# Order of the group products and the per-tile transform in the TensorE stream of the message-passing layers

A Trainium2 kernel in raw Bass, reviewed for correctness before it was run.

## The reference

~~~python
import numpy as np
import jax
import jax.numpy as jnp
def _softmax(x, axis=-1):
    return jax.nn.softmax(x, axis=axis)
def _gelu(x):
    return jax.nn.gelu(x, approximate=True)
def _silu(x):
    return jax.nn.silu(x)
def _sigmoid(x):
    return jax.nn.sigmoid(x)
def _layernorm(x, axis=-1, eps=1e-05):
    m = jnp.mean(x, axis=axis, keepdims=True)
    v = jnp.var(x, axis=axis, keepdims=True)
    return (x - m) / jnp.sqrt(v + eps)
def _scatter_add(tgt, idx, src, axis=0):
    return tgt.at[idx].add(src)
def _segment_sum(src, seg, n):
    return jax.ops.segment_sum(src, seg, n)
kernel_name = 'mk_gnn_ffn_d1_gnn_r8_6d8924'
def setup_inputs(seed: int=0):
    np.random.seed(seed)
    _w = jnp.asarray
    def _rec_inputs():
        import jax
        import jax.numpy as jnp
        _gk = jax.random.key(seed)
        x = -0.0003713 + 1 * jax.random.normal(jax.random.fold_in(_gk, 1), (6250, 256), jnp.float32)
        src = jax.random.randint(jax.random.fold_in(_gk, 2), (200000,), 0, 6250, jnp.int32)
        dst = jax.random.randint(jax.random.fold_in(_gk, 3), (200000,), 0, 6250, jnp.int32)
        _o = jnp.argsort(dst, stable=True)
        src = src[_o]
        dst = dst[_o]
        edge_type_8 = jax.random.randint(jax.random.fold_in(_gk, 12), (200000,), 0, 8, jnp.int32)
        return (x, src, dst, edge_type_8)
    x, src, dst, edge_type_8 = _rec_inputs()
    def _L0_gnn_setup():
        import jax, jax.numpy as jnp
        import numpy as np
        N, E, D, R, L = (6250, 31250, 256, 8, 3)
        key = jax.random.key(seed)
        k = jax.random.split(key, 7)
        scale = 1.0 / np.sqrt(D)
        x = jax.random.normal(k[0], (N, D), dtype=jnp.float32)
        edge_index = jax.random.randint(k[1], (2, E), 0, N, dtype=jnp.int64)
        edge_type = jax.random.randint(k[2], (E,), 0, R, dtype=jnp.int64)
        W_rel = jax.random.normal(k[3], (L, R, D, D), dtype=jnp.float32) * scale
        W_root = jax.random.normal(k[4], (L, D, D), dtype=jnp.float32) * scale
        bias = jax.random.normal(k[5], (L, D), dtype=jnp.float32) * 0.02
        return {'x': x, 'edge_index': edge_index, 'edge_type': edge_type, 'W_rel': W_rel, 'W_root': W_root, 'bias': bias}
    _L0_gnn_all = _L0_gnn_setup()
    _L0_gnn_in = {k: v for k, v in _L0_gnn_all.items() if k in ('W_rel', 'W_root', 'bias')}
    del _L0_gnn_all
    def _L0_ffn_setup():
        import jax, jax.numpy as jnp
        import numpy as np
        EPS = 1e-08
        key = jax.random.key(seed)
        kx, kw, kb = jax.random.split(key, 3)
        B, S, K, N = (64, 512, 256, 256)
        x = jax.random.normal(kx, (B, S, K), dtype=jnp.float32)
        bound_w = np.sqrt(6.0 / K) / np.sqrt(1.0 + 5.0)
        weight = jax.random.uniform(kw, (N, K), dtype=jnp.float32, minval=-bound_w, maxval=bound_w)
        bound_b = 1.0 / np.sqrt(K)
        bias = jax.random.uniform(kb, (N,), dtype=jnp.float32, minval=-bound_b, maxval=bound_b)
        return {'x': x, 'weight': weight, 'bias': bias}
    _L0_ffn_all = _L0_ffn_setup()
    _L0_ffn_in = {k: v for k, v in _L0_ffn_all.items() if k in ('weight', 'bias')}
    del _L0_ffn_all
    return {'x': x, 'src': src, 'dst': dst, 'edge_type_8': edge_type_8, 'L0_gnn_W_rel': _L0_gnn_in['W_rel'], 'L0_gnn_W_root': _L0_gnn_in['W_root'], 'L0_gnn_bias': _L0_gnn_in['bias'], 'L0_ffn_weight': _L0_ffn_in['weight'], 'L0_ffn_bias': _L0_ffn_in['bias']}
def reference(x, src, dst, edge_type_8, L0_gnn_W_rel, L0_gnn_W_root, L0_gnn_bias, L0_ffn_weight, L0_ffn_bias):
    import jax
    import jax.numpy as jnp
    def _L0_gnn_ref(x, edge_index, edge_type, W_rel, W_root, bias):
        import jax, jax.numpy as jnp
        import numpy as np
        N, E, D, R, L = (6250, 31250, 256, 8, 3)
        src, dst = (edge_index[0], edge_index[1])
        n_layers = W_rel.shape[0]
        for l in range(n_layers):
            xr = jnp.einsum('nd,rde->rne', x, W_rel[l])
            msg = xr[edge_type, src]
            agg = jax.ops.segment_sum(msg, dst, num_segments=x.shape[0])
            x = jax.nn.relu(agg + x @ W_root[l] + bias[l])
        return x
    def _L0_ffn_ref(x, weight, bias):
        import jax, jax.numpy as jnp
        import numpy as np
        EPS = 1e-08
        orig_shape = x.shape
        K = weight.shape[1]
        xf = x.reshape(-1, K)
        log_x = jnp.log(jnp.abs(xf) + EPS)
        x_sign = jnp.sign(xf)
        log_w = jnp.log(jnp.abs(weight) + EPS)
        w_sign = jnp.sign(weight)
        mx = jnp.max(log_x, axis=-1, keepdims=True)
        mw = jnp.max(log_w, axis=-1, keepdims=True)
        acc = jnp.einsum('mk,nk->mn', jnp.exp(log_x - mx), jnp.exp(log_w - mw))
        log_out = jnp.log(acc) + mx + mw.T
        out_sign = jnp.sign(jnp.einsum('mk,nk->mn', x_sign, w_sign))
        out = out_sign * jnp.exp(log_out) + bias
        return out.reshape(orig_shape[:-1] + (weight.shape[0],))
    edge_index = jnp.stack([src, dst])
    x = x + _L0_gnn_ref(_layernorm(x, axis=-1), edge_index, edge_type_8, L0_gnn_W_rel, L0_gnn_W_root, L0_gnn_bias)
    x = x + _L0_ffn_ref(_layernorm(x, axis=-1)[None], L0_ffn_weight, L0_ffn_bias)[0]
    return x
_drawn_inputs = setup_inputs
def setup_inputs(seed=0):
    import zlib
    import numpy as np
    out = dict(_drawn_inputs(seed))
    spreads = {}
    factors = {'L0_gnn_bias': 8.0, 'L0_ffn_bias': 200.0}
    for name, (base, spread) in spreads.items():
        noise = np.random.default_rng([zlib.crc32(name.encode()), seed]).standard_normal(out[name].shape)
        drawn = base * np.exp(spread * noise) if base else spread * noise
        out[name] = jnp.asarray(drawn.astype(out[name].dtype))
    for name, factor in factors.items():
        out[name] = (out[name] * factor).astype(out[name].dtype)
    return out
~~~

## The kernel before

This version passed the check below.

Parts that the change does not touch are left out, as marked.

~~~python
from contextlib import ExitStack
import concourse.bass as bass
from concourse import mybir
N, D, E, R, L = 6250, 256, 200000, 8, 3
P = 128
P_SHIFT = P.bit_length() - 1
KH = D // P
TILES = -(-N // P)
PAIRS = TILES // 2
LAST_ROWS = N - (TILES - 1) * P
NP_ = TILES * P
CH = 8
GE = CH * P
GROUPS = -(-E // GE)
FULL = E // GE
TAIL = E - FULL * GE
TAIL_CH = -(-TAIL // P)
RING = 4
BATCHES = GROUPS // RING
NO_NODE = 1 << 14
XC = 6
XCHUNKS = 8
EDGE_PIECES = 4
LN_EPS = 1e-5
LOG_EPS = 1e-8
assert TILES == XC * XCHUNKS + 1 and XC % 2 == 0 and 0 < TAIL_CH < CH and GROUPS % RING == 0 and TILES % 2 == 1
assert NP_ < NO_NODE and NP_ * R < 1 << 16
def gnn_ffn(nc, x, src, dst, etype, w_rel, w_root, gnn_bias, ffn_w, ffn_b, out):
# ... lines 29 to 31 left out
    ALU = mybir.AluOpType
    ACT = mybir.ActivationFunctionType
    AX = mybir.AxisListType.X
    ds = bass.ds
    tables = [nc.dram_tensor(f"message_table{i}", [NP_ * R, D], fp32, kind="Internal").ap() for i in range(2)]
    span_dram = nc.dram_tensor("group_span", [2, GROUPS], fp32, kind="Internal").ap()
    batch_dram = nc.dram_tensor("tile_batches", [1, TILES], i32, kind="Internal").ap()
    tables_by_node = [table.rearrange("(n r) e -> n (r e)", r=R) for table in tables]
    ctx = ExitStack()
    with ctx:
        def sb(name, shape, dt):
            return ctx.enter_context(nc.sbuf_tensor(name, shape, dt))
        def pb(name, shape, dt=fp32):
            return ctx.enter_context(nc.psum_tensor(name, shape, dt))
        def sem(name):
            return ctx.enter_context(nc.semaphore(name))
# ... lines 48 to 56 left out
        ARENA_TILES = -(-(8 * KH * R * D + 16 * KH * P) // (4 * D))
        wrel_sb = sb("wrel_sb", [P, KH, R * D], fp32)
        wroot_sb = sb("wroot_sb", [P, KH, D], fp32)
        bias_cols = sb("bias_cols", [P, L - 1, KH], fp32)
        rows = sb("rows", [P, RING * CH * D], fp32)
        stage = sb("stage", [P, 2, R * D], fp32)
        idx_all = sb("idx_all", [P, (GROUPS + RING) * CH], u16)
        dst_all = sb("dst_all", [P, (GROUPS + 1) * CH], i16)
        dst_mod = sb("dst_mod", [P, (GROUPS + 1) * CH], i16)
        in_first = sb("in_first", [P, GROUPS], fp32)
        in_second = sb("in_second", [P, GROUPS], fp32)
        own_place = sb("own_place", [P, 1], fp32)
        node_iota = sb("node_iota", [P, NP_], i16)
        idx_ring = sb("idx_ring", [P, RING, CH], u32)
        onehot = sb("onehot", [P, 2, CH, P], fp32)
        xT = sb("xT", [P, KH, P], fp32)
        xn = sb("xn", [P, 2, D], fp32)
# ... lines 74 to 79 left out
        base_row = sb("base_row", [1, GROUPS], i32)
        extra_row = sb("extra_row", [1, GROUPS], i32)
        batch_row = sb("batch_row", [1, TILES + 1], i32)
        wT = sb("wT", [P, KH, D], fp32)
# ... lines 84 to 94 left out
        CW = GROUPS * CH
# ... lines 96 to 170 left out
        lo_ready = sem("lo_ready")
        gathered = [sem(f"gathered{i}") for i in range(RING)]
        rest_gathered = sem("rest_gathered")
        onehot_ready = sem("onehot_ready")
        seg_ready = sem("seg_ready")
        acc_added = sem("acc_added")
        onehot_extra = sem("onehot_extra")
        seg_extra = sem("seg_extra")
        acc_extra = sem("acc_extra")
        group_done = sem("group_done")
        dve_mark, act_mark = sem("dve_mark"), sem("act_mark")
        pool_mark, pe_mark = sem("pool_mark"), sem("pe_mark")
        x1_ready = sem("x1_ready")
        dve_step = sem("dve_step")
# ... lines 185 to 198 left out
        def _(sp):
            def load_rel(l):
                for h in range(KH):
                    sp.dma_start(
                        wrel_sb[:, h, :].rearrange("p (r e) -> p r e", r=R),
                        w_rel[ds(l, 1), :, h * P:(h + 1) * P, :].rearrange("o r p e -> (o p) r e"),
                    ).then_inc(rel_loaded, 16)
            def load_root(l, to, loaded):
                sp.dma_start(to, w_root[ds(l, 1), :, :].rearrange("o (h p) e -> (o p) h e", p=P)).then_inc(loaded, 16)
            sp.dma_start(w_raw, ffn_w.rearrange("(h p) k -> p h k", p=P)).then_inc(ffn_loaded, 16)
            load_rel(0)
            for c, (lo, hi) in enumerate(chunks):
                end = min(hi, TILES - 1)
                sp.dma_start(x_sb[:, lo:end, :], x_full[:, lo:end, :]).then_inc(x_loaded[c], 16)
            sp.wait_ge(pads_set, 1)
            sp.dma_start(x_sb[0:LAST_ROWS, TILES - 1, :], x[(TILES - 1) * P:N, :]).then_inc(x_loaded[-1], 16)
            with nc.allow_non_contiguous_dma(reason="one bias value to a partition, half and layer"):
                sp.dma_start(bias_cols[:, :, :],
                             gnn_bias[0:L - 1, :].rearrange("l (h p) -> p l h", p=P)).then_inc(bias_cols_loaded, 16)
            load_root(1, wroot_sb[:, :, :], root_loaded)
            pieces = [(a * FULL // EDGE_PIECES, (a + 1) * FULL // EDGE_PIECES) for a in range(EDGE_PIECES)]
            for n, (a, b) in enumerate(pieces):
                for m, (to, of) in enumerate(((dst_raw, dst), (src_raw, src), (type_raw, etype))):
                    sp.wait_ge(rel_used, 8 * (3 * n + m + 1))
                    sp.dma_start(to[:, a * CH:b * CH].rearrange("p (g j) -> p g j", j=CH),
                                 of[a * GE:b * GE].rearrange("(g p j) -> p g j", p=P, j=CH)).then_inc(edges_loaded, 16)
            sp.wait_ge(w_lo_ready, KH)
            load_rel(1)
# ... lines 227 to 235 left out
            sp.dma_start(x_sb[0:LAST_ROWS, TILES - 1, :], x[(TILES - 1) * P:N, :]).then_inc(x_reloaded, 16)
            with sp.Fori(0, TILES - 1) as t:
                sp.wait_ge(out_ready, t + 1)
                sp.dma_start(out[ds(t * P, P), :],
                             x_sb[:, ds(t, 1), :].rearrange("p o d -> p (o d)")).then_inc(out_stored, 16)
            sp.wait_ge(out_ready, TILES)
            sp.dma_start(out[(TILES - 1) * P:N, :], x_sb[0:LAST_ROWS, TILES - 1, :]).then_inc(out_stored, 16)
            sp.wait_ge(out_stored, 16 * TILES)
        @block.gpsimd
        def _(pool):
            count = [0]
            def step(ins):
                count[0] += 1
                ins.then_inc(setup, 1)
                pool.wait_ge(setup, count[0])
            step(pool.memset(ident[:, :], 1.0))
            step(pool.affine_select(ident[:, :], ident[:, :], pattern=[[1, P]], compare_op=ALU.is_equal,
                                    fill=0.0, base=0, channel_multiplier=-1))
            pool.tensor_copy(ident_bf[:, :], ident[:, :]).then_inc(ident_ready, 1)
            pad = slice(FULL * CH, CW)
            pool.memset(src_raw[:, pad], 0)
            pool.memset(type_raw[:, pad], 0)
            step(pool.memset(dst_raw[:, pad], NO_NODE))
            full = FULL * GE
            for to, of in ((src_raw, src), (type_raw, etype), (dst_raw, dst)):
                for j in range(TAIL_CH):
                    n = min(P, TAIL - j * P)
                    pool.dma_start(to[0:n, FULL * CH + j:FULL * CH + j + 1],
                                   of[full + j * P:full + j * P + n].unsqueeze(1)).then_inc(tail_loaded, 16)
            half = GROUPS // 2
# ... lines 266 to 271 left out
            step(pool.tensor_copy(tile_end, batch_col))
            step(pool.iota(batch_col, pattern=[[0, 1]], base=2 * RING, channel_multiplier=RING))
            step(pool.tensor_copy(tile_pace, batch_col))
            step(pool.iota(least_place[:, 0:1], pattern=[[0, 1]], base=0, channel_multiplier=1))
            pool.tensor_copy(own_place[:, :], least_place[:, 0:1]).then_inc(iota_ready, 1)
            pool.wait_ge(edges_loaded, 16 * 3 * EDGE_PIECES)
            pool.wait_ge(tail_loaded, 16 * 3 * TAIL_CH)
            step(pool.tensor_scalar(src_raw, src_raw, float(R), None, ALU.mult))
            step(pool.tensor_tensor(src_raw, src_raw, type_raw, ALU.add))
            step(pool.tensor_copy(idx_all[:, 0:CW], src_raw))
            step(pool.tensor_copy(idx_all[:, CW:], idx_all[:, 0:RING * CH]))
            step(pool.tensor_copy(dst_all[:, 0:CW], dst_raw))
            step(pool.tensor_copy(dst_all[:, CW:CW + CH], dst_raw[:, 0:CH]))
            pool.sem_inc(dst_ready, 1)
            step(pool.tensor_copy(idx_ring[:, :, :].rearrange("p i j -> p (i j)"), idx_all[:, 0:RING * CH]))
            half = GROUPS // 2
            pool.wait_ge(span_ready, 1)
# ... lines 289 to 299 left out
            pool.wait_ge(batches_loaded, 16)
            pool.sem_inc(pool_ready, 1)
            pool.sem_inc(group_done, RING)
            for layer in range(L):
                pool.wait_ge(stored[0], 16 * (PAIRS + 1 + TILES * layer))
                if layer == 0:
                    pool.wait_ge(stored[1], 16 * PAIRS)
                pool.sem_inc(pool_mark, 1)
                def gather_batch(b, last=False):
                    for i in range(RING):
                        pool.wait_ge(group_done, layer * GROUPS + b * RING + (i + 1))
                        pool.sem_inc(pool_mark, 1)
                        n = TAIL_CH if last and i == RING - 1 else CH
                        for j in range(n):
                            s = (i * CH + j) * D
                            pool.indirect_dma_start(
                                rows[:, s:s + D], None, tables[layer % 2],
                                bass.IndirectOffsetOnAxis(ap=idx_ring[:, i, j:j + 1], axis=0),
                            ).then_inc(gathered[i] if i < RING - 1 or j < TAIL_CH else rest_gathered, 16)
                with pool.Fori(0, BATCHES - 1) as b:
                    gather_batch(b)
                gather_batch(BATCHES - 1, last=True)
        @block.tensor
        def _(pe):
            def transposes(t, buf, first=False):
                pe.wait_ge(xn_ready, t + 1)
                if not first:
                    pe.wait_ge(hi_ready, t)
                for h in range(KH):
# ... lines 329 to 333 left out
                for b in range(4):
                    pe.wait_ge(rel_used, 4 * t + (b + 1))
                    cols = slice(b * 512, (b + 1) * 512)
                    parts = [(a[:, buf, kh, :], w[:, kh, cols]) for kh in range(KH)
                             for a, w in ((x_hi, w_hi), (x_hi, w_lo), (x_lo, w_hi))]
                    for n, (a, w) in enumerate(parts):
                        last = nc.tensor.matmul(rel[b][:, :], a, w, start=(n == 0), stop=(n == len(parts) - 1))
                    last.then_inc(rel_ready, 1)
            def transposed_sums(layer, t):
                for h in range(KH):
                    if layer == 0:
                        x_tile = x_sb[:, ds(t, 1), :].rearrange("p o (h n) -> p (o h) n", h=KH)
                        for kh in range(KH):
                            nc.tensor.matmul(tr_h[:, h, :], first_wroot[:, kh, h * P:(h + 1) * P], x_tile[:, kh, :],
                                             start=(kh == 0), stop=False)
                    if h == 0:
                        pe.wait_ge(sums_taken, TILES * layer + t + 1)
                        pe.sem_inc(pe_mark, 1)
                    if layer == 0:
                        last = nc.tensor.matmul(tr_h[:, h, :], xn[:, 0, h * P:(h + 1) * P], ident[:, :],
                                                start=False, stop=True)
                    else:
                        last = nc.tensor.transpose(tr_h[:, h, :], xn[:, 0, h * P:(h + 1) * P], ident[:, :])
                return last
            def transform(layer, t):
                transposed_sums(layer, t).then_inc(tr_ready, 1)
                pe.wait_ge(xT_ready, TILES * layer + t + 1)
                for b in range(4):
                    pe.wait_ge(rel_used, 4 * (TILES * (layer + 1) + t) + (b + 1))
                    for kh in range(KH):
                        last = nc.tensor.matmul(rel[b][:, :], xT[:, kh, :], wrel_sb[:, kh, b * 512:(b + 1) * 512],
                                                start=(kh == 0), stop=(kh == KH - 1))
                    last.then_inc(rel_ready, 1)
                pe.wait_ge(root_used, TILES * layer + t + 1)
                for kh in range(KH):
                    last = nc.tensor.matmul(root_ps, xT[:, kh, :], wroot_sb[:, kh, :], start=(kh == 0), stop=(kh == KH - 1))
                last.then_inc(root_ready, 1)
            extras = pe.alloc_register("pe_extras")
            pe.reg_mov(extras, 0)
            def products(i):
                for j in range(CH):
                    s = (i * CH + j) * D
                    last = nc.tensor.matmul(seg[i % 2], onehot[:, i % 2, j, :], rows[:, s:s + D],
                                            start=(j == 0), stop=(j == CH - 1))
                return last
            def batches(layer, t):
                first = pe.value_load(batch_row[0:1, ds(t, 1)], min_val=0, max_val=BATCHES)
                end = pe.value_load(batch_row[0:1, ds(t + 1, 1)], min_val=0, max_val=BATCHES)
                with pe.If(end > first):
                    with pe.Fori(first, end) as b:
                        for i in range(RING):
                            pe.wait_ge(onehot_ready, layer * GROUPS + b * RING + (i + 1))
                            if i < RING - 1:
                                pe.wait_ge(gathered[i], (layer * BATCHES + b + 1) * (16 * CH))
                            else:
                                pe.wait_ge(gathered[i], (layer * BATCHES + b + 1) * (16 * TAIL_CH))
                                pe.sem_inc(pe_mark, 1)
                                with pe.If(b < BATCHES - 1):
                                    pe.wait_ge(rest_gathered, (layer * (BATCHES - 1) + b + 1) * (16 * (CH - TAIL_CH)))
                                    pe.sem_inc(pe_mark, 1)
                            products(i).then_inc(seg_ready, 1)
                            more = pe.value_load(extra_row[0:1, ds(b * RING + i, 1)], min_val=0, max_val=TILES)
                            with pe.If(more > 0):
                                with pe.Fori(0, more):
                                    pe.wait_ge(onehot_extra, pe.snap(extras, min_val=0, max_val=1 << 20) + 1)
                                    products(i).then_inc(seg_extra, 1)
                                    pe.reg_add(extras, extras, 1)
            pe.wait_ge(ident_ready, 1)
            pe.wait_ge(w_ready, 1)
            for m in range(KH):
                for kh in range(KH):
                    nc.tensor.transpose(rel[m][:, kh * P:(kh + 1) * P], w_raw[:, m, kh * P:(kh + 1) * P], ident[:, :])
                    nc.tensor.transpose(rel[2 + m][:, :].bitcast(bf16)[:, kh * P:(kh + 1) * P],
                                        w_sgn[:, m, kh * P:(kh + 1) * P], ident_bf[:, :])
                last = nc.tensor.matmul(root_ps[:, m * P:(m + 1) * P], ones, diag[:, m, :], start=True, stop=True)
            last.then_inc(w_transposed, 1)
            transposes(0, 0, first=True)
            pe.wait_ge(w_lo_ready, KH)
            pe.wait_ge(w_taken, 1)
            with pe.Fori(0, PAIRS) as i:
                transposes(2 * i + 1, 1)
                split_transform(2 * i, 0)
                transposes(2 * i + 2, 0)
                split_transform(2 * i + 1, 1)
            split_transform(TILES - 1, 0)
            pe.wait_ge(pool_ready, 1)
            for layer in range(L - 1):
                batches(layer, 0)
                if layer == 0:
                    pe.wait_ge(first_root_loaded, 16)
                pe.wait_ge(rel_loaded, 32 * (layer + 2))
                pe.wait_ge(root_loaded, 16 * (layer + 1))
                with pe.Fori(1, TILES) as t:
                    batches(layer, t)
                    transform(layer, t - 1)
                transform(layer, TILES - 1)
            with pe.Fori(0, TILES) as t:
                batches(L - 1, t)
                pe.wait_ge(sgn_ready, t + 1)
                for h in range(KH):
                    nc.tensor.transpose(sgn_ps[:, h, :], sgn[:, h * P:(h + 1) * P], ident_bf[:, :])
                pe.wait_ge(mag_ready, t + 1)
                for h in range(KH):
                    last = nc.tensor.transpose(mag_ps[:, h, :], mag[:, h * P:(h + 1) * P], ident[:, :])
                last.then_inc(mag_transposed, 1)
                pe.wait_ge(sgnT_ready, t + 1)
                for h in range(KH):
                    nc.tensor.matmul(lns_sign_ps, sgnT[:, h, :], wsT[:, h, :], start=(h == 0), stop=(h == KH - 1))
                pe.wait_ge(magT_ready, t + 1)
                for h in range(KH):
                    last = nc.tensor.matmul(lns_ps, magT[:, h, :], wT[:, h, :], start=(h == 0), stop=(h == KH - 1))
                last.then_inc(lns_ready, 1)
        @block.scalar
        def _(act):
            def sums_of(t):
                return acc[:, ds(t, 1), :].rearrange("p o d -> p (o d)")
            def seed(T, t):
                act.wait_ge(root_ready, T + 1)
                act.sem_inc(act_mark, 1)
                nc.scalar.copy(sums_of(t), root_ps).then_inc(root_used, 1)
            def store(T, t, buf, table, free):
                if free is not None:
                    act.wait_ge(stored[buf], free)
                for b in range(4):
                    act.wait_ge(rel_ready, 4 * T + (b + 1))
                    nc.scalar.copy(stage[:, buf, b * 512:(b + 1) * 512], rel[b][:, :]).then_inc(rel_used, 1)
                act.wait_ge(rel_used, 4 * (T + 2))
                act.dma_start(tables_by_node[table][ds(t * P, P), :], stage[:, buf, :]).then_inc(stored[buf], 16)
            def deviations(lo, hi):
                return nc.scalar.activation(moments[:, lo:hi, 1:2], moments[:, lo:hi, 1:2], ACT.Sqrt, bias=eps_col[:, :])
            def chunk_deviations(c):
                act.wait_ge(var_ready, c + 1)
                deviations(*chunks[c]).then_inc(std_ready, 1)
            def take(t, buf):
                act.wait_ge(tr_ready, t + 1)
                act.sem_inc(act_mark, 1)
                nc.scalar.copy(x_sb[:, ds(t, 1), :].rearrange("p o d -> p (o d)"), tr)
                nc.scalar.copy(x_hi[:, buf, :, :], tr_h).then_inc(hi_ready, 1)
            def pair(i, ahead=None, first=False):
                take(2 * i + 1, 1)
                if ahead is not None:
                    chunk_deviations(ahead)
                store(2 * i, 2 * i, 0, 0, None if first else 16 * i)
                take(2 * i + 2, 0)
                store(2 * i + 1, 2 * i + 1, 1, 0, None if first else 16 * i)
            act.sem_inc(root_used, 1)
            act.sem_inc(rel_used, 4)
            act.wait_ge(rel_loaded, 32)
            for h in range(KH):
# ... lines 483 to 491 left out
            take(0, 0)
            pair(0, first=True)
            for c in range(XCHUNKS):
                last_pair = (c + 1) * XC // 2 - 1
                with act.Fori(max(c * XC // 2, 1), last_pair) as i:
                    pair(i)
                pair(last_pair, ahead=c + 1 if c + 1 < XCHUNKS else None)
            store(TILES - 1, TILES - 1, 0, 0, 16 * PAIRS)
            act.wait_ge(pool_ready, 1)
            act.wait_ge(bias_cols_loaded, 16)
            for layer in range(L - 1):
                with act.Fori(0, TILES) as t:
                    T = TILES * (layer + 1) + t
                    end = act.value_load(batch_row[0:1, ds(t + 1, 1)], min_val=0, max_val=BATCHES)
                    act.wait_ge(group_done, layer * GROUPS + end * RING + RING)
                    act.sem_inc(act_mark, 1)
                    nc.scalar.copy(xn[:, 0, :], sums_of(t)).then_inc(sums_taken, 1)
                    act.wait_ge(tr_ready, T + 1)
                    act.sem_inc(act_mark, 1)
                    for h in range(KH):
                        last = nc.scalar.activation(xT[:, h, :], tr_h[:, h, :], ACT.Relu,
# ... lines 513 to 515 left out
                    seed(TILES * layer + t, t)
            with act.Fori(0, TILES) as t:
                act.wait_ge(var_ready, t + (XCHUNKS + 1))
                deviations(TILES, TILES + 1).then_inc(std_ready, 1)
# ... lines 520 to 526 left out
        def _(dve):
# ... lines 528 to 530 left out
            def tile_of(t):
                return x_sb[:, ds(t, 1), :].rearrange("p o d -> p (o d)")
            def pair_stats(t, n, k):
                for m in range(n):
                    ins = nc.vector.bn_stats(stats[:, m, :], tile_of(t + m))
                ins.then_inc(stats_ready, 1)
                dve.wait_ge(stats_ready, k + 1)
                dve.sem_inc(dve_mark, 1)
                for m in range(n):
                    ins = nc.vector.bn_aggr(tile_moments[:, m, :], stats[:, m, :])
                ins.then_inc(moments_ready, 1)
                dve.wait_ge(moments_ready, k + 1)
                return nc.vector.tensor_copy(moments[:, ds(t, n), :], tile_moments[:, 0:n, :])
            def inverse(lo, hi):
                return nc.vector.reciprocal(moments[:, lo:hi, 1:2], moments[:, lo:hi, 1:2])
            def norm_tile(t, buf, wait=True):
                if wait:
                    dve.wait_ge(tr_ready, t - 1)
                scalars = moments[:, ds(t, 1), :].rearrange("p o a -> p (o a)")
                nc.vector.tensor_scalar(xn[:, buf, :], tile_of(t), scalars[:, 0:1], scalars[:, 1:2],
                                        ALU.subtract, ALU.mult).then_inc(xn_ready, 1)
# ... lines 552 to 558 left out
            for h in range(KH):
                chained(base, k + 1, nc.vector.tensor_single_scalar(w_sgn[:, h, :], w_raw[:, h, :], 0.0, ALU.is_lt))
                chained(base, k + 2, nc.vector.scalar_tensor_tensor(w_sgn[:, h, :], w_raw[:, h, :], 0.0, w_sgn[:, h, :], ALU.is_gt, ALU.subtract))
                chained(base, k + 3, nc.vector.scalar_tensor_tensor(mag, w_raw[:, h, :], -1.0, w_raw[:, h, :], ALU.mult, ALU.max))
                chained(base, k + 4, nc.vector.tensor_scalar(w_raw[:, h, :], mag, LOG_EPS, None, ALU.add))
                chained(base, k + 5, nc.vector.reduce_max(wmax[:, h:h + 1], w_raw[:, h, :], AX))
                chained(base, k + 6, nc.vector.reciprocal(wmax[:, 2 + h:3 + h], wmax[:, h:h + 1]))
                chained(base, k + 7, nc.vector.tensor_scalar(w_raw[:, h, :], w_raw[:, h, :], wmax[:, 2 + h:3 + h], None, ALU.mult))
                k += 7
            dve.wait_ge(ident_ready, 1)
            for h in range(KH):
                last = nc.vector.tensor_scalar(diag[:, h, :], ident[:, :], wmax[:, h:h + 1], None, ALU.mult)
            last.then_inc(w_ready, 1)
            base += k
# ... lines 573 to 577 left out
            def passes_and_batches():
# ... lines 579 to 584 left out
                nc.vector.tensor_single_scalar(dst_mod[:, :], dst_all[:, :], (P - 1) | NO_NODE, ALU.bitwise_and)
                nc.vector.tensor_copy(extra_row[:, :], greatest[0:1, :])
                nc.vector.tensor_copy(base_row[:, :], least[0:1, :])
                nc.vector.tensor_copy(least_place, least)
                span_link(1, nc.vector.tensor_tensor(narrow, greatest, least, ALU.subtract))
                nc.vector.tensor_single_scalar(extra_row[:, :], extra_row[:, :], P_SHIFT, ALU.arith_shift_right)
                nc.vector.tensor_single_scalar(base_row[:, :], base_row[:, :], P_SHIFT, ALU.arith_shift_right)
                nc.vector.tensor_single_scalar(least_place, least_place, P - 1, ALU.bitwise_and)
                span_link(2, nc.vector.tensor_single_scalar(narrow, narrow, float(P), ALU.is_lt))
                nc.vector.scalar_tensor_tensor(in_first[:, :], least_place, own_place[:, :], narrow, ALU.is_le, ALU.mult)
                nc.vector.scalar_tensor_tensor(in_second[:, :], least_place, own_place[:, :], narrow, ALU.is_gt, ALU.mult)
                span_link(3, nc.vector.tensor_tensor(extra_row[:, :], extra_row[:, :], base_row[:, :], ALU.subtract))
                span_link(4, nc.vector.tensor_single_scalar(extra_row[:, :], extra_row[:, :], 1.0, ALU.add))
                nc.vector.scalar_tensor_tensor(extra_row[:, :], narrow[0:1, :], 0.0, extra_row[:, :], ALU.is_equal, ALU.mult)
                span_link(5, nc.vector.scalar_tensor_tensor(least_by_tile, least[0:TILES, :], tile_end, group_no, ALU.is_lt, ALU.mult))
                span_link(6, nc.vector.reduce_max(need, least_by_tile, AX))
                span_link(7, nc.vector.tensor_scalar(need, need, tile_pace, float(GROUPS), ALU.max, ALU.min))
                span_link(8, nc.vector.tensor_scalar(batch_col, need, float(RING - 1), None, ALU.add))
                nc.vector.tensor_single_scalar(batch_col, batch_col, RING.bit_length() - 1, ALU.arith_shift_right).then_inc(batches_ready, 1)
            def keep_low(t, buf):
                dve.wait_ge(hi_ready, t + 1)
                nc.vector.tensor_tensor(x_lo[:, buf, :, :].rearrange("p h n -> p (h n)"), tile_of(t),
                                        x_hi[:, buf, :, :].bitcast(fp32).rearrange("p h n -> p (h n)"),
                                        ALU.subtract).then_inc(lo_ready, 1)
            def pair(i, ahead=None, first=False, stats_ahead=True):
                norm_tile(2 * i + 1, 1, wait=not first)
                keep_low(2 * i, 0)
                if stats_ahead:
                    last = pair_stats(2 * i + XC, 2, i + XC // 2)
                if ahead is not None:
                    if ahead == XCHUNKS - 1:
                        last = pair_stats(TILES - 1, 1, PAIRS)
                    last.then_inc(var_ready, 1)
                    invert_chunk(ahead)
                norm_tile(2 * i + 2, 0, wait=not first)
                keep_low(2 * i + 1, 1)
            def invert_chunk(c):
# ... lines 622 to 628 left out
            dve.wait_ge(x_loaded[0], 16)
            with dve.Fori(0, XC // 2 - 1) as i:
                pair_stats(2 * i, 2, i)
            pair_stats(XC - 2, 2, XC // 2 - 1).then_inc(var_ready, 1)
            invert_chunk(0)
            norm_tile(0, 0, wait=False)
            dve.wait_ge(x_loaded[1], 16)
            pair(0, first=True)
            for c in range(XCHUNKS):
                more = c + 1 < XCHUNKS
                if c > 0 and more:
                    dve.wait_ge(x_loaded[c + 1], 32 if c + 1 == XCHUNKS - 1 else 16)
                last_pair = (c + 1) * XC // 2 - 1
                if not more:
                    passes_and_batches()
                with dve.Fori(max(c * XC // 2, 1), last_pair) as i:
                    pair(i, stats_ahead=more)
                pair(last_pair, ahead=c + 1 if more else None, stats_ahead=more)
                if c == 1:
                    group_spans()
# ... lines 649 to 651 left out
            dve.wait_ge(pool_ready, 1)
            extras = dve.alloc_register("dve_extras")
            dve.reg_mov(extras, 0)
            def make_onehot(buf, nodes, of, g):
                return nc.vector.tensor_tensor(
                    onehot[:, buf, :, :],
                    nodes.unsqueeze(1).to_broadcast([P, CH, P]),
                    of[:, ds(g * CH, CH)].unsqueeze(2).to_broadcast([P, CH, P]), ALU.is_equal)
            def onehot_by_place(buf, g):
                return make_onehot(buf, node_iota[:, 0:P], dst_mod, g)
            def onehot_in_tile(buf, tile, g):
                return make_onehot(buf, node_iota[:, ds(tile * P, P)], dst_all, g)
            def sums_of(tile):
                return acc[:, ds(tile, 1), :].rearrange("p o d -> p (o d)")
            def add_where(buf, tile, mask, g):
                return nc.vector.scalar_tensor_tensor(sums_of(tile), seg[buf], mask[:, ds(g, 1)], sums_of(tile),
                                                      ALU.mult, ALU.add)
            def base_of(g):
                return dve.value_load(base_row[0:1, ds(g, 1)], min_val=0, max_val=TILES - 1)
            def batch(layer, b):
                for i in range(RING):
                    g = b * RING + i
                    q = layer * GROUPS + g
                    onehot_by_place((i + 1) % 2, g + 1).then_inc(onehot_ready, 1)
                    first = base_of(g)
                    dve.wait_ge(seg_ready, q + 1)
                    dve.sem_inc(dve_mark, 1)
                    add_where(i % 2, first, in_first, g)
                    add_where(i % 2, first + 1, in_second, g).then_inc(acc_added, 1)
                    dve.wait_ge(acc_added, q + 1)
                    dve.sem_inc(dve_mark, 1)
                    more = dve.value_load(extra_row[0:1, ds(g, 1)], min_val=0, max_val=TILES)
                    with dve.If(more > 0):
                        with dve.Fori(0, more) as k:
                            tile = nc.s_assert_within(first + k, 0, TILES - 1, skip_runtime_bounds_check_because="the group's greatest destination lies in the last of these tiles")
                            done = dve.snap(extras, min_val=0, max_val=1 << 20)
                            onehot_in_tile(i % 2, tile, g).then_inc(onehot_extra, 1)
                            dve.wait_ge(seg_extra, done + 1)
                            dve.sem_inc(dve_mark, 1)
                            nc.vector.tensor_tensor(sums_of(tile), sums_of(tile), seg[i % 2], ALU.add).then_inc(acc_extra, 1)
                            dve.wait_ge(acc_extra, done + 1)
                            dve.reg_add(extras, extras, 1)
                    nc.vector.tensor_copy(idx_ring[:, i, :], idx_all[:, ds((g + RING) * CH, CH)]).then_inc(group_done, 1)
            onehot_by_place(0, 0).then_inc(onehot_ready, 1)
            dve.wait_ge(acc_cleared, 1)
            with dve.Fori(0, L - 1) as layer:
                dve.wait_ge(root_used, TILES * layer + 1)
                dve.sem_inc(dve_mark, 1)
                with dve.Fori(0, BATCHES) as b:
                    batch(layer, b)
            dve.wait_ge(root_used, TILES * (L - 1) + 1)
            dve.wait_ge(x_reloaded, 32)
            dve.wait_ge(biases_loaded, 32)
            with dve.Fori(0, TILES) as t:
                start = dve.value_load(batch_row[0:1, ds(t, 1)], min_val=0, max_val=BATCHES)
                end = dve.value_load(batch_row[0:1, ds(t + 1, 1)], min_val=0, max_val=BATCHES)
                with dve.If(end > start):
                    with dve.Fori(start, end) as b:
                        batch(L - 1, b)
                c = base + t * 8
                chained(c, 1, nc.vector.tensor_tensor(x1, sums_of(t), bias_bc, ALU.add))
# ... lines 713 to 715 left out
                dve.wait_ge(stats_ready, PAIRS + 2 + t)
                dve.sem_inc(dve_mark, 1)
                nc.vector.bn_aggr(moments[:, TILES, :], stats[:, 0, :]).then_inc(var_ready, 1)
                dve.wait_ge(std_ready, t + (XCHUNKS + 1))
# ... lines 720 to 724 left out
                chained(c, 2, nc.vector.scalar_tensor_tensor(mag, xn[:, 0, :], -1.0, xn[:, 0, :], ALU.mult, ALU.max))
                chained(c, 3, nc.vector.tensor_scalar(mag, mag, LOG_EPS, None, ALU.add))
                chained(c, 4, nc.vector.reduce_max(mmax[:, 0:1], mag, AX))
                chained(c, 5, nc.vector.reciprocal(mmax[:, 1:2], mmax[:, 0:1]))
                nc.vector.tensor_scalar(mag, mag, mmax[:, 1:2], None, ALU.mult).then_inc(mag_ready, 1)
                chained(c, 6, nc.vector.tensor_tensor(x1, x1, fbias_bc, ALU.add))
                dve.wait_ge(mag_transposed, t + 1)
# ... lines 732 to 738 left out
_INS = ["x", "src", "dst", "edge_type_8", "L0_gnn_W_rel", "L0_gnn_W_root", "L0_gnn_bias", "L0_ffn_weight", "L0_ffn_bias"]
_OUTS = [((N, D), "float32")]
def kernel(**inputs):
    import numpy as _np
    import concourse.bacc as _bacc
    from concourse import mybir as _mybir
    from concourse.bass_utils import run_bass_kernel_spmd as _run
    nc = _bacc.Bacc("TRN2", target_bir_lowering=False, num_devices=1)
    arrays, args = {}, []
    for name in _INS:
        a = _np.ascontiguousarray(inputs[name])
        arrays[f"in_{name}_dram"] = a
        args.append(nc.dram_tensor(f"in_{name}_dram", a.shape, _mybir.dt.from_np(a.dtype), kind="ExternalInput").ap())
    for i, (shape, dtype) in enumerate(_OUTS):
        dt = _mybir.dt.from_np(_np.dtype(dtype))
        args.append(nc.dram_tensor(f"out_{i}_dram", shape, dt, kind="ExternalOutput").ap())
# ... lines 755 to 759 left out
~~~

## The change

In the first two GNN layers, the TensorE loop used to run all of tile t's edge batches and then the transform of tile t-1. The new version peels the first batch of the tile. It runs that batch's first two groups, then `transform(layer, t - 1)` through the `between` callback, then the last two groups and any further batches. VectorE thus has products queued on both sides of the transform, and ScalarE can start evacuating and storing tile t-1 earlier.

~~~diff
--- before.py
+++ after.py
@@ -375,30 +375,46 @@
                     s = (i * CH + j) * D
                     last = nc.tensor.matmul(seg[i % 2], onehot[:, i % 2, j, :], rows[:, s:s + D],
                                             start=(j == 0), stop=(j == CH - 1))
                 return last
-            def batches(layer, t):
+            def group_products(layer, b, i):
+                pe.wait_ge(onehot_ready, layer * GROUPS + b * RING + (i + 1))
+                if i < RING - 1:
+                    pe.wait_ge(gathered[i], (layer * BATCHES + b + 1) * (16 * CH))
+                else:
+                    pe.wait_ge(gathered[i], (layer * BATCHES + b + 1) * (16 * TAIL_CH))
+                    pe.sem_inc(pe_mark, 1)
+                    with pe.If(b < BATCHES - 1):
+                        pe.wait_ge(rest_gathered, (layer * (BATCHES - 1) + b + 1) * (16 * (CH - TAIL_CH)))
+                        pe.sem_inc(pe_mark, 1)
+                products(i).then_inc(seg_ready, 1)
+                more = pe.value_load(extra_row[0:1, ds(b * RING + i, 1)], min_val=0, max_val=TILES)
+                with pe.If(more > 0):
+                    with pe.Fori(0, more):
+                        pe.wait_ge(onehot_extra, pe.snap(extras, min_val=0, max_val=1 << 20) + 1)
+                        products(i).then_inc(seg_extra, 1)
+                        pe.reg_add(extras, extras, 1)
+            def batches(layer, t, between=None):
                 first = pe.value_load(batch_row[0:1, ds(t, 1)], min_val=0, max_val=BATCHES)
                 end = pe.value_load(batch_row[0:1, ds(t + 1, 1)], min_val=0, max_val=BATCHES)
+                if between is None:
+                    with pe.If(end > first):
+                        with pe.Fori(first, end) as b:
+                            for i in range(RING):
+                                group_products(layer, b, i)
+                    return
                 with pe.If(end > first):
-                    with pe.Fori(first, end) as b:
+                    b = nc.s_assert_within(first, 0, BATCHES - 1, skip_runtime_bounds_check_because="a batch is left, so the first is below the count")
+                    for i in range(RING // 2):
+                        group_products(layer, b, i)
+                between()
+                with pe.If(end > first):
+                    b = nc.s_assert_within(first, 0, BATCHES - 1, skip_runtime_bounds_check_because="a batch is left, so the first is below the count")
+                    for i in range(RING // 2, RING):
+                        group_products(layer, b, i)
+                    with pe.Fori(first + 1, end) as b:
                         for i in range(RING):
-                            pe.wait_ge(onehot_ready, layer * GROUPS + b * RING + (i + 1))
-                            if i < RING - 1:
-                                pe.wait_ge(gathered[i], (layer * BATCHES + b + 1) * (16 * CH))
-                            else:
-                                pe.wait_ge(gathered[i], (layer * BATCHES + b + 1) * (16 * TAIL_CH))
-                                pe.sem_inc(pe_mark, 1)
-                                with pe.If(b < BATCHES - 1):
-                                    pe.wait_ge(rest_gathered, (layer * (BATCHES - 1) + b + 1) * (16 * (CH - TAIL_CH)))
-                                    pe.sem_inc(pe_mark, 1)
-                            products(i).then_inc(seg_ready, 1)
-                            more = pe.value_load(extra_row[0:1, ds(b * RING + i, 1)], min_val=0, max_val=TILES)
-                            with pe.If(more > 0):
-                                with pe.Fori(0, more):
-                                    pe.wait_ge(onehot_extra, pe.snap(extras, min_val=0, max_val=1 << 20) + 1)
-                                    products(i).then_inc(seg_extra, 1)
-                                    pe.reg_add(extras, extras, 1)
+                            group_products(layer, b, i)
             pe.wait_ge(ident_ready, 1)
             pe.wait_ge(w_ready, 1)
             for m in range(KH):
                 for kh in range(KH):
@@ -423,10 +439,9 @@
                     pe.wait_ge(first_root_loaded, 16)
                 pe.wait_ge(rel_loaded, 32 * (layer + 2))
                 pe.wait_ge(root_loaded, 16 * (layer + 1))
                 with pe.Fori(1, TILES) as t:
-                    batches(layer, t)
-                    transform(layer, t - 1)
+                    batches(layer, t, between=lambda: transform(layer, t - 1))
                 transform(layer, TILES - 1)
             with pe.Fori(0, TILES) as t:
                 batches(L - 1, t)
                 pe.wait_ge(sgn_ready, t + 1)
~~~

## The check

The check is the build for the chip, then a run in the instruction-level simulator with its race detector on. The run must end, and the outputs must be finite and agree with the reference within bounds. The ways it can end:

A. it passes
B. a data race: two accesses to the same memory (SBUF, PSUM or DRAM) that nothing orders, a PSUM bank conflict among them
C. a semaphore race: a wait that different increments can meet, or an increment or clear that is not ordered with a wait and can change what the wait sees
D. deadlock or hang: instructions wait on each other for ever, whether the build finds the cycle, the simulator stops, or the run times out
E. NaN or inf turns up in an output or on the way
F. wrong values: finite, but they differ from the reference by more than the check allows
G. a read of memory that was never written or still holds another tile's data, or an access out of bounds
H. the build refuses the kernel: no space, an operand or instruction that the hardware rules do not allow, or a check of the builder such as low-precision accumulation
I. the chip stops the program with an error

## The review, before the run

**Trip counts.** GROUPS = 196, BATCHES = 49, TILES = 49. `tile_pace` is 8 + 4·tile, and a tile holds about 4096 edges, which is one batch. So `batch_row[t+1]` should be min(t+2, 49). For t = 1..47, `first` = t+1 and `end` = t+2. The peeled code runs the one batch, and `pe.Fori(first + 1, end)` has zero trips. At t = 48 both values are 49, both Ifs are skipped, and `between()` still runs because it stands outside them. Each group is therefore issued once, in the old order, and `seg_ready` still rises by 196 a layer.

**Least trusted place.** `with pe.Fori(first + 1, end) as b:` is empty in every ordinary trip and has no guard of its own. Every other loop with a run-time bound sits under an If that excludes zero trips: `pe.If(more > 0)`, `dve.If(end > start)`, `pe.If(end > first)`. If the loop tested only at its bottom, t = 1 would also run batch 3, and t = 2 would run it again. The second run would read `onehot` and `rows` while VectorE and the gathers refill them, and `seg_ready` would run ahead. That would be a race or a hang. Nothing shown says the loop needs one trip. A counted loop with dynamic bounds most naturally tests on entry, so this is the main residual risk.

**Deadlock.** `transform(t-1)` waits on `sums_taken`. ScalarE gives it after `group_done` reaches `layer*GROUPS + end*RING + RING`, with `end = batch_row[t]`, which equals this trip's `first`. Every batch below `first` has already been issued by TensorE. VectorE can finish those batches without products from the current one. ScalarE's store and seed of t-2 need only the previous transform and its DMA. No cycle results.

**acc.** The seed of tile t-1 for the next layer now comes earlier relative to VectorE's additions. Groups from `first` on have least destination at or beyond tile t, because `least_by_tile` counts every group below `tile_end`. They touch `first` and `first + 1`, in tile numbers at least t. Older additions are ordered by `acc_added`, then `group_done`, then ScalarE's wait. The next layer waits for `root_used` at `TILES * layer + 1`.

**seg and onehot.** A product into `seg[i % 2]` waits for `onehot_ready`. VectorE raises it only after `acc_added` of the group two back, so the old sum has been read. Moving the transform does not weaken this.

**PSUM.** By the Trainium skill's PSUM page, a start matmul clears written bits over its whole bank and quadrants. The transform falls between complete groups (`stop=(j == CH - 1)`), so no open accumulation is cut. Its writes already overlapped VectorE's reads of `seg` before, so no new bank pairing appears. `tr_h` is rewritten only after the earlier `xT_ready` wait, `rel` after `rel_used`, and `root_ps` after `root_used`.

**xn, xT, stage.** ScalarE rewrites them after `tr_ready`, `rel_ready`/`root_ready` and `stored`. These waits are unchanged.

**Gathers.** Slot counts use the same formula. For the peeled last batch, b = 48, `pe.If(b < BATCHES - 1)` skips `rest_gathered`. TAIL_CH = 3, and the other five chunks hold older finite rows under zero one-hots.

**Indices and build.** `s_assert_within(first, 0, BATCHES - 1, ...)` stands inside the If, where first < end ≤ 49. So `b*RING + i` ≤ 195 fits `extra_row`. The same call form is used on VectorE. The lambda runs at once, so `t` is current. `first` and `end` live across the transform, which adds little register pressure.

**Weights and tables.** `rel_loaded`, `root_loaded` and `first_root_loaded` are still waited before the loop. Gathers read `tables[layer % 2]`, and the next layer still waits for all `stored` counts.

**Numerics.** The order of additions within each tile is unchanged.

A 0.66, B 0.10, C 0.02, D 0.14, E 0.01, F 0.02, G 0.02, H 0.03, I 0.00

Forecast: A.

## The result

The version failed with a data race.

~~~text
RaceCondition: Single-core race (core 0)
READ(rows) without proper synchronization with prior op WRITE(rows) that updates gathered0 to 528, but this READ only waited on gathered0 >= 512. The prior op is SDMA packets on SWDGE queue 0 (qPoolDynamic) engines 0,1,2,3,4,5,6,7,8,9,10,11,12,13,14,15 (#146 on engine 0).
Prior Instruction I-219 :  PL DMACopy out=[dt.float32@rows_set:[[8192, 128], [1, 256]]] in=[dt.float32@message_table0_set:[[256, 50176], [1, 256]], dt.uint32@idx_ring_set:[[32, 128], [1, 1]], R[Pool_last_index_217]] queue=qPoolDynamic mode=Copy oob_is_err=True cce_op=AluOpType.bypass single_packet=False ant_dge_precooked=False  update:S[gathered0]+=16
Current Instruction I-1288 :  PE Matmult wait:S[gathered0]>=R[PE_tmp_1285] out=[dt.float32@bank0_set:[[512, 128], [1, 256]]] in=[dt.float32@rows_set:[[8192, 128], [1, 256]], dt.float32@onehot_set:[[2048, 128], [1, 128]]] start_tensor_calc=True stop_tensor_calc=False tile_size=(128, 128) tile_position=(0, 0) 
~~~

## The repair

A later version passed the same check. Against the failing version:

~~~diff
--- before.py
+++ after.py
@@ -405,18 +405,19 @@
                 with pe.If(end > first):
                     b = nc.s_assert_within(first, 0, BATCHES - 1, skip_runtime_bounds_check_because="a batch is left, so the first is below the count")
                     for i in range(RING // 2):
                         group_products(layer, b, i)
                 between()
                 with pe.If(end > first):
                     b = nc.s_assert_within(first, 0, BATCHES - 1, skip_runtime_bounds_check_because="a batch is left, so the first is below the count")
                     for i in range(RING // 2, RING):
                         group_products(layer, b, i)
+                with pe.If(end > first + 1):
                     with pe.Fori(first + 1, end) as b:
                         for i in range(RING):
                             group_products(layer, b, i)
             pe.wait_ge(ident_ready, 1)
             pe.wait_ge(w_ready, 1)
             for m in range(KH):
                 for kh in range(KH):
                     nc.tensor.transpose(rel[m][:, kh * P:(kh + 1) * P], w_raw[:, m, kh * P:(kh + 1) * P], ident[:, :])
                     nc.tensor.transpose(rel[2 + m][:, :].bitcast(bf16)[:, kh * P:(kh + 1) * P],
~~~

## Why

**The fault.** The change peels the first batch of a tile and leaves the rest to `with pe.Fori(first + 1, end) as b:`. That loop stands under `pe.If(end > first)`, which guarantees one batch, and the peeled code has already taken it. When `end` equals `first + 1` the range is empty, and the body still runs once with `b = first + 1`. Before the change, the loop was `pe.Fori(first, end)` under the same If, so its range was never empty there.

**Counting to the message.** One batch adds `16 * CH` = 128 to `gathered[0]`. The read's bound of 512 is `(layer * BATCHES + b + 1) * 128` with layer 0 and b = 3. The write that brings the semaphore to 528 is the first chunk of batch 4 in ring slot 0. So products for batch 3 read slot 0 while nothing ordered them against its refill for batch 4.

That refill cannot come before batch 3's own products. Pool waits for `group_done` at 4·4 + 1 = 17. RING = 4 of that is the initial credit, so group 12, slot 0 of batch 3, must be done. VectorE finishes group 12 only after `seg_ready` reaches 13. The flagged read is therefore a second run of batch 3.

By the pace of 8 + 4·tile groups, `batch_row[t + 1]` is t + 2:

- t = 0 runs batches 0 and 1.
- t = 1 has first 2 and end 3. The peeled code runs batch 2, then `Fori(3, 3)` runs batch 3, correctly synchronised.
- t = 2 has first 3. The peeled code runs batch 3 again. `onehot_ready` at 13 and `gathered0` at 512 are already met, so neither wait holds TensorE back while Pool refills slot 0.

The empty loop at t = 1 also left after batch 3. Had it run batch 4, TensorE would have waited for 640, and the write to 528 would have been ordered.

**What would have followed (not run).** The repeat also raises `seg_ready` four counts too far, so VectorE could take sums that are not its own. At t = 47, `Fori(49, 49)` would wait for `gathered[0]` at 6400, while layer 0 gives only 49·128 = 6272. The rest needs layer 1's gathers. Those wait for stores whose transforms TensorE has not issued, so the kernel would hang.

**The repair.** It closes the If after the peeled half and puts the loop under `with pe.If(end > first + 1):`. It changes behaviour only where `end == first + 1`, which is every trip from 1 to 47 by the count above. It removes the repeated batch itself, so it is a cure: each batch again runs once, and its waits hold. No wait or semaphore was altered.

The split into `RING // 2` halves, the `between` callback, `s_assert_within` and the earlier place of `transform` have nothing to do with the fault. All stay in the version that passed.

**Not settled.** How `Fori` is lowered is not shown. That its body runs once on an empty range follows from the message and the repair together. Some lines that fill `batch_row` are left out, so the trip numbers rest on the visible pace formula.

## On a chip

If the loop behaves on the chip as in the simulator, the harm is real: TensorE could read `rows` while DMAs write it, and the extra `seg_ready` counts would let VectorE add wrong sums, with a hang at the layer's end by the count. This rests on the code and the tool message; no chip run is shown.

## The review in hindsight

The review named the cause but chose another letter. Under "Least trusted place" it picked out the unguarded `pe.Fori(first + 1, end)` and even worked out the outcome: "t = 1 would also run batch 3, and t = 2 would run it again", with `rows` read during the refill. That matches the tool's 512 against 528.

The step that went wrong was: "Nothing shown says the loop needs one trip. A counted loop with dynamic bounds most naturally tests on entry". That assumed the loop's behaviour instead of reading it from the code.

The code pointed the other way. `pe.If(more > 0)` and `dve.If(more > 0)` stand over `Fori(0, more)`, and `pe.If(end > first)` and `dve.If(end > start)` over the batch loops. All four would be needless if an empty range were skipped. The review listed three of these guards, used them to call the loop its main risk, and still gave them too little weight. With 47 of the 48 trips making the range empty, the pattern should have decided the forecast. Its "Trip counts" had already stated "has zero trips" as a fact, and its clearances of `seg_ready`, `onehot` and the gathers rested on it. Between the letters, B was the likelier first failure: batch 3 is repeated at t = 2, long before the hang at t = 47.

## What to carry to other kernels

When a first iteration is peeled off a loop with run-time bounds, move the guard along with the lower bound: a test that proved `end > first` does not prove `end > first + 1`. Work out how often the remaining range is empty, and do not assume that an empty range skips the body. If the kernel wraps each such loop in an If, treat that as a sign that it must. Waits for "at least" a count worked out from the iteration's number do not stop a repeated iteration, because its counts have already been reached.
